# A change to a kernel

A Trainium2 kernel in Tile for eight cores. Each change is traced through the code before it is run; then its result is given, and at the end why.

## The inputs

From the reference program:

~~~python
kernel_name = 'mk_flamingo_gated_d1_seqx_r4_9298f4'
~~~

The reference program's inputs, by name, type and shape, before any split over the cores:

~~~text
x: bfloat16 [1, 2048, 256]
ctx_1024: bfloat16 [1, 1601, 256]
g_xattn: bfloat16 [1]
g_ffn: bfloat16 [1]
L0_xattn_Wq: bfloat16 [256, 256]
L0_xattn_bq: bfloat16 [256]
L0_xattn_Wk: bfloat16 [256, 256]
L0_xattn_bk: bfloat16 [256]
L0_xattn_Wv: bfloat16 [256, 256]
L0_xattn_bv: bfloat16 [256]
L0_xattn_Wo: bfloat16 [256, 256]
L0_xattn_bo: bfloat16 [256]
L0_ffn_router_weight: bfloat16 [8, 256]
L0_ffn_gate_up_proj: bfloat16 [8, 256, 256]
L0_ffn_down_proj: bfloat16 [8, 256, 128]
L0_ffn_shared_gate_w: bfloat16 [512, 256]
L0_ffn_shared_up_w: bfloat16 [512, 256]
L0_ffn_shared_down_w: bfloat16 [256, 512]
L0_ffn_shared_expert_gate_w: bfloat16 [1, 256]
~~~

## The kernel

This version passes the check below.

~~~python
import contextlib
import numpy as np
import concourse.bass as bass
import concourse.tile as tile
from concourse import mybir
from concourse.masks import make_identity
BF = mybir.dt.bfloat16
F32 = mybir.dt.float32
U32 = mybir.dt.uint32
ACT = mybir.ActivationFunctionType
ALU = mybir.AluOpType
ET = mybir.EngineType
NK = 1601
NKT = 13
H = 16
KCH = [(0, 256), (256, 768), (768, 1280), (1280, 1601)]
FILL0 = {
    1: [("k", 1, 0), ("k", 1, 1)],
    3: [("v", 0), ("v", 1)],
    5: [("k", 2, 0)],
    7: [("k", 2, 1), ("v", 2)],
    9: [("v", 3)],
    11: [("k", 3, 0), ("v", 4)],
    13: [("k", 3, 1)],
    15: [("v", 5), ("q0",)],
    17: [("v", 6), ("q1", 0)],
    19: [("q1", 1), ("late",)],
}
COLS = {"k": 1024, "v": 1024, "q0": 256, "q1": 256, "late": 32}
STEPS1 = {23: 1, 24: 1, 27: 1, 29: 2, 31: 2, 33: 2, 35: 1, 36: 1, 37: 1, 39: 2}
DEN_LO, DEN_HI = 1e-30, 1e30
WARM_HEAD = (5, 1, 2)
WARM_COLS = 1550
WARM_O = {20: 1, 22: 2, 23: 1, 25: 1, 26: 1, 41: 2}
WARM_END = 3
WARM_TAIL = (8, 2, 6, 4)
def input_shard_spec():
    return {"x": (None, ("core_a", "core_b", "hbm"), None)}
def kernel(tc, ins, outs):
    nc = tc.nc
    out = outs[0]
    x = ins["x"]
    ctx = ins["ctx_1024"]
    es = contextlib.ExitStack()
    with es:
        es.enter_context(tc.manual_schedule(engines={ET.Pool, ET.PE, ET.DVE, ET.Activation}))
        W = es.enter_context(tc.sbuf_pool(name="w", bufs=1))
        wk = es.enter_context(tc.sbuf_pool(name="wk", bufs=2))
        PP = es.enter_context(tc.sbuf_pool(name="pp", bufs=6))
        PO = es.enter_context(tc.psum_pool(name="po", bufs=2))
        ps_es = contextlib.ExitStack()
        PS = ps_es.enter_context(tc.psum_pool(name="ps", bufs=1))
        def wt(shape, dt, name):
            return W.tile(shape, dt, name=name)
        xs = wt([128, 2, 256], BF, "xs")
        nc.sync.dma_start(xs[:], x[0].rearrange("(t p) f -> p t f", p=128))
        wqk = wt([128, 2, 2, 256], BF, "wqk")
        nc.scalar.dma_start(wqk[:, 0], ins["L0_xattn_Wk"][:, :].rearrange("(a p) f -> p a f", p=128))
        nc.scalar.dma_start(wqk[:, 1], ins["L0_xattn_Wq"][:, :].rearrange("(a p) f -> p a f", p=128))
        WkT = wt([128, 2, 256], BF, "WkT")
        WqT = wt([128, 2, 256], BF, "WqT")
        WvT = wt([128, 2, 256], BF, "WvT")
        WoT = wt([128, 2, 272], BF, "WoT")
        ctxT = wt([128, 2, 1616], BF, "ctxT")
        WguT = wt([128, 2, 2048], BF, "WguT")
        WdT = wt([128, 1, 2048], BF, "WdT")
        WsgT = wt([128, 2, 512], BF, "WsgT")
        WsuT = wt([128, 2, 512], BF, "WsuT")
        WsdT = wt([128, 4, 256], BF, "WsdT")
        def tdma(dst, src):
            nc.sync.dma_start_transpose(dst, src)
        tdma(ctxT[:, :, 0:256], ctx[0, 0:256, :])
        tdma(ctxT[:, :, 256:768], ctx[0, 256:768, :])
        tdma(WvT[:], ins["L0_xattn_Wv"][:, :])
        tdma(ctxT[:, :, 768:1600], ctx[0, 768:1600, :])
        tdma(WoT[:, :, 0:256], ins["L0_xattn_Wo"][:, :])
        gu = ins["L0_ffn_gate_up_proj"][:, :, :].rearrange("e i h -> (e i) h")
        tdma(WsgT[:], ins["L0_ffn_shared_gate_w"][:, :])
        tdma(WsuT[:], ins["L0_ffn_shared_up_w"][:, :])
        tdma(WguT[:, :, 0:1024], gu[0:1024])
        tdma(WguT[:, :, 1024:2048], gu[1024:2048])
        tdma(WsdT[:], ins["L0_ffn_shared_down_w"][:, :])
        tdma(WdT[:], ins["L0_ffn_down_proj"][:, :, :].rearrange("e h i -> (e h) i"))
        zz = wt([128, 512], BF, "zz")
        nc.vector.memset(zz[:], 0.0)
        ones = wt([128, 1], BF, "ones")
        nc.vector.memset(ones[:], 1.0)
        nh = wt([128, 1], F32, "nh")
        nc.vector.memset(nh[:], -0.5)
        scr = wt([128, 2], F32, "scr")
        nc.scalar.activation(scr[:, 0:1], zz[:, 0:1], ACT.Exp)
        ident = wt([128, 128], BF, "ident")
        make_identity(nc, ident[:])
        iota = np.zeros((128, 20), np.float32)
        par = (np.arange(128) // 16) % 2
        iota[:, 0] = 0.25 * (par == 0)
        iota[:, 1] = 0.25 * (par == 1)
        iota[:, 2:10] = np.arange(8)[None, :]
        iota[:, 16:20] = np.arange(128)[:, None] // 32 == np.arange(4)[None, :]
        cst = wt([128, 20], F32, "cst")
        tab = nc.inline_tensor(iota)
        nc.gpsimd.dma_start(cst[:], tab[:])
        bcol = wt([128, 2, 2], BF, "bcol")
        nc.gpsimd.dma_start(bcol[:, 0, :], ins["L0_xattn_bk"][:].rearrange("(m p) -> p m", p=128))
        nc.gpsimd.dma_start(bcol[:, 1, :], ins["L0_xattn_bq"][:].rearrange("(m p) -> p m", p=128))
        gg = wt([128, 2], BF, "gg")
        nc.gpsimd.dma_start(gg[:, 0:1], ins["g_xattn"][:].partition_broadcast(128))
        def dummy(dst, n):
            nc.tensor.matmul(dst, zz[:, 0:128], zz[:, 0:n], start=True, stop=True)
        def rstd(dst, var):
            ve = wk.tile([128, 1], F32, name="ve")
            nc.vector.tensor_scalar(ve[:], var, 1e-5, None, ALU.add)
            nc.gpsimd.tensor_tensor(dst, ve[:], nh[:], ALU.pow)
        dS = PS.tile([128, 2, 512], F32, name="sB")
        for _ in range(WARM_HEAD[0]):
            dummy(dS[:, 0, :], 512)
        mv = wt([128, 2, 2], F32, "mv")
        rs = wt([128, 2], F32, "rs")
        for t in range(2):
            st = wk.tile([128, 6], F32, name="st")
            nc.vector.bn_stats(st[:], xs[:, t, :])
            nc.vector.bn_aggr(mv[:, t, :], st[:])
            rstd(rs[:, t:t + 1], mv[:, t, 1:2])
        def xnorm(t):
            xn = wk.tile([128, 256], BF, name="xn")
            nc.vector.tensor_scalar(xn[:], xs[:, t, :], mv[:, t, 0:1], rs[:, t:t + 1], ALU.subtract, ALU.mult)
            return xn
        for c in range(2):
            tp = PO.tile([128, 2, 128], BF, name="o")
            for a in range(2):
                nc.tensor.transpose(tp[:, a, :], wqk[:, 0, a, c * 128:(c + 1) * 128], ident[:])
            nc.scalar.copy(WkT[:, c, :].rearrange("p (a f) -> p a f", a=2), tp[:])
        bkq = wt([128, 2, 2], F32, "bkq")
        nc.gpsimd.tensor_copy(bkq[:], bcol[:])
        nc.gpsimd.dma_start(gg[:, 1:2], ins["g_ffn"][:].partition_broadcast(128))
        bvb = wt([128, 256], BF, "bvb")
        nc.gpsimd.dma_start(bvb[:], ins["L0_xattn_bv"][:].partition_broadcast(128))
        V = wt([128, NKT, H, 17], BF, "V")
        nc.gpsimd.memset(V[:, :, :, 16:17], 1.0)
        identf = wt([128, 128], F32, "identf")
        nc.gpsimd.tensor_copy(identf[:], ident[:])
        bob = wt([128, 256], BF, "bob")
        nc.gpsimd.dma_start(bob[:], ins["L0_xattn_bo"][:].partition_broadcast(128))
        wr = wt([16, 256], BF, "wr")
        nc.gpsimd.dma_start(wr[0:8, :], ins["L0_ffn_router_weight"][:, :])
        nc.gpsimd.dma_start(wr[8:9, :], ins["L0_ffn_shared_expert_gate_w"][:, :])
        nc.gpsimd.dma_start(
            ctxT[:, :, 1600:1601],
            ctx[0, 1600:1601, :].rearrange("o (c p) -> p c o", p=128),
        )
        KT = wt([128, 2, 1664], BF, "KT")
        tg = wt([128, 2], F32, "tg")
        bvt = wt([128, 256], F32, "bvt")
        def kproj_mm(ch, m, dst=None):
            k0, k1 = KCH[ch]
            kp = PO.tile([128, 512], F32, name="o") if dst is None else dst
            for c in range(2):
                nc.tensor.matmul(kp[:, 0:k1 - k0], WkT[:, c, m * 128:(m + 1) * 128], ctxT[:, c, k0:k1],
                                 start=(c == 0), stop=(c == 1))
            return kp
        def kproj_ev(kp, ch, m, eng="v"):
            k0, k1 = KCH[ch]
            if eng == "v":
                nc.vector.tensor_scalar(KT[:, m, k0:k1], kp[:, 0:k1 - k0], bkq[:, 0, m:m + 1], None, ALU.add)
            else:
                nc.scalar.activation(KT[:, m, k0:k1], kp[:, 0:k1 - k0], ACT.Identity, bias=bkq[:, 0, m:m + 1])
        def vproj(i):
            kts = [kt for kt in (2 * i, 2 * i + 1) if kt < NKT]
            n = min(128, NK - kts[0] * 128)
            w = len(kts)
            vp = PO.tile([128, 2, 256], F32, name="o")
            for a, kt in enumerate(kts):
                for c in range(2):
                    nc.tensor.matmul(vp[0:n, a, :], ctxT[:, c, kt * 128:kt * 128 + n], WvT[:, c, :],
                                     start=(c == 0), stop=(c == 1))
            nc.vector.scalar_tensor_tensor(
                V[0:n, kts[0]:kts[0] + w, :, 0:16],
                vp[0:n, 0:w, :].rearrange("p a (h d) -> p a h d", d=16), tg[0:n, 0:1],
                bvt[0:n, :].rearrange("p (h d) -> p h d", d=16).unsqueeze(1).to_broadcast([n, w, 16, 16]),
                ALU.mult, ALU.add)
        xnT = wt([128, 2, 256], BF, "xnT")
        Qb = wt([128, 2, 2, 256], BF, "Qb")
        def q_in(t, xn):
            tp = PO.tile([128, 2, 128], BF, name="o")
            for c in range(2):
                nc.tensor.transpose(tp[:, c, :], xn[:, c * 128:(c + 1) * 128], ident[:])
            nc.vector.tensor_copy(xnT[:, :, t * 128:(t + 1) * 128], tp[:])
        def q_mm(t, m):
            qp = PO.tile([128, 128], F32, name="o")
            for c in range(2):
                nc.tensor.matmul(qp[:], WqT[:, c, m * 128:(m + 1) * 128], xnT[:, c, t * 128:(t + 1) * 128],
                                 start=(c == 0), stop=(c == 1))
            return qp
        def q_ev(qp, t, m):
            ts = slice(t * 128, (t + 1) * 128)
            nc.vector.scalar_tensor_tensor(
                Qb[:, m, :, ts], qp[:].unsqueeze(1).to_broadcast([128, 2, 128]), bkq[:, 1, m:m + 1],
                cst[:, 0:2].unsqueeze(2).to_broadcast([128, 2, 128]), ALU.add, ALU.mult)
        for _ in range(WARM_HEAD[1]):
            dummy(dS[:, 0, :], 512)
        tq = PS.tile([128, 4, 128], BF, name="pv")
        for c in range(2):
            for a in range(2):
                nc.tensor.transpose(tq[:, 2 * c + a, :], wqk[:, 1, a, c * 128:(c + 1) * 128], ident[:])
        nc.scalar.copy(WqT[:].rearrange("p c (a f) -> p (c a) f", a=2), tq[:])
        q_in(0, xnorm(0))
        kk = PS.tile([128, 3, 512], F32, name="sA")
        for m in range(2):
            kproj_mm(0, m, kk[:, m, :])
        for m in range(2):
            kproj_ev(kk[:, m, :], 0, m, "s")
        for m in range(2):
            q_ev(q_mm(0, m), 0, m)
        for _ in range(WARM_HEAD[2]):
            dummy(dS[:, 0, :], 512)
        xn1 = xnorm(1)
        qg = wt([128, 2], F32, "qg")
        nc.scalar.activation(tg[:, 0:1], gg[:, 0:1], ACT.Tanh)
        def gates():
            nc.vector.tensor_scalar(bvt[:], bvb[:], tg[:, 0:1], None, ALU.mult)
            nc.scalar.activation(tg[:, 1:2], gg[:, 1:2], ACT.Tanh)
            for i, v in enumerate((0.25, 0.5)):
                nc.gpsimd.tensor_scalar(qg[:, i:i + 1], tg[:, 1:2], v, None, ALU.mult)
        xb = wt([128, 2, 256], F32, "xb")
        xbc = wt([128, 256], F32, "xbc")
        wos = wt([128, 2], F32, "wos")
        wrT = wt([128, 2, 9], F32, "wrT")
        def run_fill(u):
            if u[0] == "v":
                vproj(u[1])
            elif u[0] == "k":
                kproj_ev(kproj_mm(u[1], u[2]), u[1], u[2])
            elif u[0] == "q0":
                q_in(1, xn1)
            elif u[0] == "q1":
                q_ev(q_mm(1, u[1]), 1, u[1])
            else:
                for t in range(2):
                    nc.vector.scalar_tensor_tensor(xb[:, t, :], bob[:], tg[:, 0:1], xs[:, t, :], ALU.mult, ALU.add)
                st = wk.tile([128, 6], F32, name="st")
                nc.vector.bn_stats(st[:], xb[:, 1, :])
                mvb = wk.tile([128, 2], F32, name="mvb")
                nc.vector.bn_aggr(mvb[:], st[:])
                nc.vector.tensor_scalar(xbc[:], xb[:, 1, :], mvb[:, 0:1], None, ALU.subtract)
                nc.vector.reduce_sum(wos[:], WoT[:, :, 0:256], axis=mybir.AxisListType.X)
                nc.vector.tensor_scalar(WoT[:, :, 256:257], wos[:].unsqueeze(2), 1.0 / 256, None, ALU.mult)
                wp = PO.tile([128, 2, 16], BF, name="o")
                for c in range(2):
                    nc.tensor.transpose(wp[:, c, 0:9], wr[0:9, c * 128:(c + 1) * 128], ident[0:9, 0:9])
                nc.vector.tensor_copy(wrT[:], wp[:, :, 0:9])
        SZ = {"sA": 3, "sB": 2}
        def groups(tags, partial):
            full = [(kt, j) for kt in range(NKT - 1) for j in range(4)]
            part = [(NKT - 1, j) for j in range(4)]
            gs = []
            for k, tag in enumerate(tags):
                src, w = (part, 2) if k in partial else (full, SZ[tag])
                gs.append((tag, src[:w]))
                del src[:w]
            assert not full and not part
            return gs
        def emit_s(t, tag, g):
            n = min(128, NK - g[0][0] * 128)
            nb = len(g)
            S = PS.tile([128, SZ[tag], 512], F32, name=tag)
            for m in range(2):
                for b, (kt, j) in enumerate(g):
                    r = slice(32 * j, 32 * j + 32)
                    nc.tensor.matmul(
                        S[0:n, b, m * 256:(m + 1) * 256].rearrange("p (r q) -> p r q", r=2),
                        KT[r, m, kt * 128:kt * 128 + n],
                        Qb[r, m, :, t * 128:(t + 1) * 128], start=True, stop=True)
            P = PP.tile([128, 3, 512], BF, name="P")
            nc.scalar.activation(P[0:n, 0:nb, :], S[0:n, 0:nb, :], ACT.Exp)
            return P
        pvs = {}
        def emit_pv(t, g, P, first, last):
            if first:
                pvs[t] = PS.tile([128, 512], F32, name="pv")
            pv = pvs[t]
            k, tot = 0, 4 * len(g)
            for b, (kt, j) in enumerate(g):
                n = min(128, NK - kt * 128)
                for c4 in range(4):
                    h = (c4 // 2) * 8 + 2 * j + (c4 % 2)
                    nc.tensor.matmul(pv[:, h * 17:(h + 1) * 17], P[0:n, b, c4 * 128:(c4 + 1) * 128],
                                     V[0:n, kt, h, :], start=(first and k == 0),
                                     stop=(last and k == tot - 1), skip_group_check=True)
                    k += 1
        def warm_pv(t, k):
            for _ in range(k):
                nc.tensor.matmul(pvs[t][:, 272:512], zz[:, 0:128], zz[:, 0:240], start=False, stop=False,
                                 skip_group_check=True)
        mines = [wt([128, 256], BF, "mine0"), wt([128, 258], BF, "mine1")]
        cnt = wt([128, 2], F32, "cnt")
        def in_range(t, dn):
            ge = wk.tile([128, 16], F32, name="ge")
            nc.vector.tensor_scalar(ge[:], dn, DEN_LO, None, ALU.is_ge)
            ok = wk.tile([128, 16], F32, name="ok")
            nc.vector.scalar_tensor_tensor(ok[:], dn, DEN_HI, ge[:], ALU.is_le, ALU.mult)
            nc.vector.reduce_sum(cnt[:, t:t + 1], ok[:], axis=mybir.AxisListType.X)
            if t == 1:
                nc.vector.tensor_tensor(mines[1][:, 256:258], cnt[:, 0:1].to_broadcast([128, 2]),
                                        cnt[:, 1:2].to_broadcast([128, 2]), ALU.add)
        def ffn(pv, xbt, dst, tail, warm, t=None):
            sc = 1 if tail else 0
            pvv = pv[:, 0:272].rearrange("p (h e) -> p h e", e=17)
            den = wk.tile([128, 16], F32, name="den")
            rec = wk.tile([128, 16], F32, name="rec")
            nc.vector.reciprocal(rec[:], pvv[:, :, 16])
            att = wk.tile([128, 16, 16], F32, name="att")
            nc.vector.tensor_tensor(att[:], pvv[:, :, 0:16], rec[:].unsqueeze(2).to_broadcast([128, 16, 16]), ALU.mult)
            nc.vector.tensor_copy(den[:], pvv[:, :, 16])
            yield 0
            warm(0)
            af = att[:].rearrange("p h d -> p (h d)")
            tp = PO.tile([128, 2, 128], F32, name="o")
            for c in range(2):
                nc.tensor.transpose(tp[:, c, :], af[:, c * 128:(c + 1) * 128], identf[:])
            aH = wk.tile([128, 2, 128], BF, name="aH")
            aL = wk.tile([128, 2, 128], BF, name="aL")
            nc.vector.tensor_copy(aH[:], tp[:])
            nc.vector.tensor_tensor(aL[:], tp[:], aH[:], ALU.subtract)
            if t is not None:
                in_range(t, den[:])
            yield 256
            warm(1)
            wo = PO.tile([128, 256], F32, name="o")
            for k, a in enumerate((aH, aL)):
                for c in range(2):
                    nc.tensor.matmul(wo[:], a[:, c, :], WoT[:, c, 0:256], start=(k == 0 and c == 0),
                                     stop=(k == 1 and c == 1))
            x1 = wk.tile([128, 256], F32, name="x1")
            nc.vector.tensor_tensor(x1[:], wo[:], xbt, ALU.add)
            st = wk.tile([128, 6], F32, name="st")
            nc.vector.bn_stats(st[:], x1[:])
            mv2 = wk.tile([128, 2], F32, name="mv2")
            nc.vector.bn_aggr(mv2[:], st[:])
            rs2 = wk.tile([128, 1], F32, name="rs2")
            rstd(rs2[:], mv2[:, 1:2])
            xn2 = wk.tile([128, 256], BF, name="xn2")
            nc.vector.tensor_scalar(xn2[:], x1[:], mv2[:, 0:1], rs2[:], ALU.subtract, ALU.mult)
            xn2f = wk.tile([128, 256], F32, name="xn2f")
            nc.vector.tensor_scalar(xn2f[:], x1[:], mv2[:, 0:1], rs2[:], ALU.subtract, ALU.mult)
            yield 1024
            warm(2)
            tp2 = PO.tile([128, 2, 128], BF, name="o")
            for c in range(2):
                nc.tensor.transpose(tp2[:, c, :], xn2[:, c * 128:(c + 1) * 128], ident[:])
            xT = wk.tile([128, 2, 128], BF, name="xT")
            nc.vector.tensor_copy(xT[:], tp2[:])
            tp3 = PO.tile([128, 2, 128], F32, name="o")
            for c in range(2):
                nc.tensor.transpose(tp3[:, c, :], xn2f[:, c * 128:(c + 1) * 128], identf[:])
            xTf = wk.tile([128, 2, 128], F32, name="xTf")
            if tail:
                nc.scalar.copy(xTf[:], tp3[:])
            else:
                nc.vector.tensor_copy(xTf[:], tp3[:])
            yield 512
            actT = wk.tile([128, 12, 128], BF, name="actT")
            cwb = []
            wv = wk.tile([128, 1], F32, name="wv")
            x1s = wk.tile([128, 256], F32, name="x1s")
            lg = wk.tile([128, 2], F32, name="lg")
            mf = wk.tile([128, 2], F32, name="mf")
            th2 = wk.tile([128, 2], F32, name="th2")
            cwh = wk.tile([128, 8], BF, name="cwh")
            AB = wk.tile([128, 4, 8], F32, name="AB")
            def router_a():
                lp = PO.tile([128, 16], F32, name="o")
                for c in range(2):
                    nc.tensor.matmul(lp[:, 0:9], xTf[:, c, :], wrT[:, c, :], start=(c == 0), stop=(c == 1))
                mx = wk.tile([128, 8], F32, name="mx")
                mi = wk.tile([128, 8], U32, name="mi")
                nc.vector.max(mx[:], lp[:, 0:8])
                nc.vector.tensor_tensor(lg[:, 0:1], mx[:, 1:2], mx[:, 0:1], ALU.subtract)
                nc.vector.max_index(mi[:], mx[:], lp[:, 0:8])
                nc.vector.tensor_copy(lg[:, 1:2], lp[:, 8:9])
                nc.scalar.activation(th2[:], lg[:, 0:2], ACT.Tanh, scale=0.5)
                nc.vector.tensor_copy(mf[:], mi[:, 0:2])
                nc.vector.tensor_tensor(AB[:, 0:2, :], cst[:, 2:10].unsqueeze(1).to_broadcast([128, 2, 8]),
                                        mf[:].unsqueeze(2).to_broadcast([128, 2, 8]), ALU.is_equal)
                nc.vector.tensor_tensor(AB[:, 2, :], AB[:, 0, :], AB[:, 1, :], ALU.add)
                nc.vector.tensor_tensor(AB[:, 3, :], AB[:, 1, :], AB[:, 0, :], ALU.subtract)
            def router_b():
                nc.vector.scalar_tensor_tensor(cwh[:], AB[:, 3, :], th2[:, 0:1], AB[:, 2, :], ALU.mult, ALU.add)
                nc.vector.tensor_scalar(wv[:], th2[:, 1:2], 1.0, qg[:, sc:sc + 1], ALU.add, ALU.mult)
            def bcast(i):
                cb = PO.tile([128, 4, 128], F32, name="o")
                for k in range(4):
                    e = 4 * i + k
                    nc.tensor.matmul(cb[:, k, :], cwh[:, e:e + 1].to_broadcast([128, 128]), ident[:],
                                     start=True, stop=True)
                cwb.append(cb)
            def down(fs, ks, lo=0, hi=99):
                for n, k in enumerate(ks):
                    if not lo <= n < hi:
                        continue
                    rhs = WdT[:, 0, k * 256:(k + 1) * 256] if k < 8 else WsdT[:, k - 8, :]
                    nc.tensor.matmul(fs, actT[:, k, :], rhs, start=(n == 0), stop=(n == len(ks) - 1))
            if t is None:
                act = wk.tile([128, 12, 128], BF, name="act")
                def token_mm(w, o):
                    T = PO.tile([128, 512], F32, name="o")
                    for c in range(2):
                        nc.tensor.matmul(T[:], xT[:, c, :], w[:, c, o:o + 512], start=(c == 0), stop=(c == 1))
                    return T
                def glu(o, G, U, shp):
                    th = wk.tile([128, 512], BF, name="thx")
                    thv = th[:, 0:shp[0] * 128].rearrange("p (e f) -> p e f", f=128)
                    nc.scalar.activation(thv, G, ACT.Tanh, scale=0.5)
                    a = wk.tile([128, 4, 128], F32, name="a4")
                    nc.vector.scalar_tensor_tensor(a[:, 0:shp[0], :], thv, 1.0, G, ALU.add, ALU.mult)
                    nc.vector.tensor_tensor(o, a[:, 0:shp[0], :], U, ALU.mult)
                router_a()
                router_b()
                for p in range(4):
                    T = token_mm(WguT, p * 512)[:].rearrange("p (e g f) -> p e g f", e=2, g=2)
                    b2 = wk.tile([128, 2, 128], F32, name="b2")
                    glu(b2[:], T[:, :, 0, :], T[:, :, 1, :], (2,))
                    nc.vector.tensor_tensor(act[:, 2 * p:2 * p + 2, :], b2[:],
                                            cwh[:, 2 * p:2 * p + 2].unsqueeze(2).to_broadcast([128, 2, 128]), ALU.mult)
                G, U = token_mm(WsgT, 0), token_mm(WsuT, 0)
                glu(act[:, 8:12, :], G[:].rearrange("p (e f) -> p e f", f=128), U[:].rearrange("p (e f) -> p e f", f=128), (4,))
                for b in range(3):
                    T = PO.tile([128, 4, 128], BF, name="o")
                    for k in range(4):
                        nc.tensor.transpose(T[:, k, :], act[:, 4 * b + k, :], ident[:])
                    nc.vector.tensor_copy(actT[:, 4 * b:4 * b + 4, :], T[:])
                fs = PO.tile([128, 256], F32, name="o")
                down(fs[:], range(8, 12))
                nc.vector.scalar_tensor_tensor(x1s[:], fs[:], wv[:], x1[:], ALU.mult, ALU.add)
                fe = PO.tile([128, 256], F32, name="o")
                down(fe[:], range(8))
                nc.vector.scalar_tensor_tensor(dst, fe[:], qg[:, sc:sc + 1], x1s[:], ALU.mult, ALU.add)
            elif not tail:
                bx = wk.tile([128, 8, 128], F32, name="bx")
                def gu_unit(p):
                    T = PO.tile([128, 4, 128], F32, name="o")
                    if p < 4:
                        ws = [(WguT, (2 * p + i) * 256 + 128 * k) for k in range(2) for i in range(2)]
                    else:
                        ws = [(w, (p - 4) * 256 + 128 * i) for w in (WsgT, WsuT) for i in range(2)]
                    for s, (w, o) in enumerate(ws):
                        for c in range(2):
                            nc.tensor.matmul(T[:, s, :], w[:, c, o:o + 128], xT[:, c, :],
                                             start=(c == 0), stop=(c == 1))
                    a = wk.tile([128, 2, 128], F32, name="a")
                    th = wk.tile([128, 2, 128], BF, name="th")
                    nc.scalar.activation(th[:], T[:, 0:2, :], ACT.Tanh, scale=0.5)
                    nc.vector.scalar_tensor_tensor(a[:], th[:], 1.0, T[:, 0:2, :], ALU.add, ALU.mult)
                    o = actT[:, 2 * p:2 * p + 2, :] if p >= 4 else bx[:, 2 * p:2 * p + 2, :]
                    nc.vector.tensor_tensor(o, a[:], T[:, 2:4, :], ALU.mult)
                router_a()
                gu_unit(4)
                yield 1024
                router_b()
                gu_unit(5)
                yield 1024
                for p in range(4):
                    gu_unit(p)
                    yield 1024
                for i in range(2):
                    bcast(i)
                    nc.vector.tensor_tensor(actT[:, 4 * i:4 * i + 4, :], bx[:, 4 * i:4 * i + 4, :], cwb[i][:], ALU.mult)
                    yield 512
                fs = PO.tile([128, 256], F32, name="o")
                down(fs[:], range(8, 12))
                nc.vector.scalar_tensor_tensor(x1s[:], fs[:], wv[:], x1[:], ALU.mult, ALU.add)
                yield 1024
                fe = PO.tile([128, 256], F32, name="o")
                down(fe[:], range(8), 0, 4)
                yield 1024
                down(fe[:], range(8), 4, 8)
                nc.vector.scalar_tensor_tensor(dst, fe[:], qg[:, sc:sc + 1], x1s[:], ALU.mult, ALU.add)
        def tail_ffn(warm):
            pvv = pvs[1][:, 0:272].rearrange("p (h e) -> p h e", e=17)
            rec = wk.tile([128, 16], F32, name="rec")
            nc.vector.reciprocal(rec[:], pvv[:, :, 16])
            att = wk.tile([128, 16, 16], F32, name="att")
            for c in range(2):
                hs = slice(8 * c, 8 * c + 8)
                nc.vector.tensor_tensor(att[:, hs, :], pvv[:, hs, 0:16],
                                        rec[:, hs].unsqueeze(2).to_broadcast([128, 8, 16]), ALU.mult)
            den = wk.tile([128, 16], F32, name="den")
            nc.vector.tensor_copy(den[:], pvv[:, :, 16])
            yield
            warm(0)
            af = att[:].rearrange("p h d -> p (h d)")
            aH, aL, tps = [], [], []
            for c in range(2):
                tp = PO.tile([128, 128], F32, name="o")
                nc.tensor.transpose(tp[:], af[:, c * 128:(c + 1) * 128], identf[:])
                tps.append(tp)
                aH.append(wk.tile([128, 128], BF, name="aH%d" % c))
                aL.append(wk.tile([128, 128], BF, name="aL%d" % c))
            nc.vector.tensor_copy(aH[0][:], tps[0][:])
            nc.scalar.copy(aH[1][:], tps[1][:])
            for c in range(2):
                nc.vector.tensor_tensor(aL[c][:], tps[c][:], aH[c][:], ALU.subtract)
            warm(1)
            wo = PT.tile([128, 512], F32, name="g1")
            for k, (a, c) in enumerate(((aH, 0), (aL, 0), (aH, 1), (aL, 1))):
                nc.tensor.matmul(wo[:, 0:257], a[c][:], WoT[:, c, 0:257], start=(k == 0), stop=(k == 3))
            x1c = wk.tile([128, 256], F32, name="x1c")
            nc.vector.scalar_tensor_tensor(x1c[:], wo[:, 0:256], wo[:, 256:257], xbc[:], ALU.subtract, ALU.add)
            warm(2)
            xt = PT.tile([128, 2, 128], F32, name="u1")
            for c in range(2):
                nc.tensor.transpose(xt[:, c, :], x1c[:, c * 128:(c + 1) * 128], identf[:])
            st = wk.tile([128, 6], F32, name="st")
            nc.vector.bn_stats(st[:], x1c[:])
            mv2 = wk.tile([128, 2], F32, name="mv2")
            nc.vector.bn_aggr(mv2[:], st[:])
            rs2 = wk.tile([128, 1], F32, name="rs2")
            rstd(rs2[:], mv2[:, 1:2])
            xT = wk.tile([128, 2, 128], BF, name="xT")
            nc.scalar.copy(xT[:], xt[:])
            xTf = wk.tile([128, 2, 128], F32, name="xTf")
            nc.vector.tensor_copy(xTf[:], xt[:])
            warm(3)
            def token_mm(name, w, o):
                T = PT.tile([128, 512], F32, name=name)
                for c in range(2):
                    nc.tensor.matmul(T[:], xT[:, c, :], w[:, c, o:o + 512], start=(c == 0), stop=(c == 1))
                return T
            Gs = token_mm("g2", WsgT, 0)
            Us = token_mm("u2", WsuT, 0)
            lp = PO.tile([128, 16], F32, name="o")
            for c in range(2):
                nc.tensor.matmul(lp[:, 0:9], xTf[:, c, :], wrT[:, c, :], start=(c == 0), stop=(c == 1))
            Ts = [token_mm(("g0", "u0", "g1", "u1")[p], WguT, p * 512) for p in range(4)]
            x1 = wk.tile([128, 256], F32, name="x1")
            nc.vector.tensor_tensor(x1[:], wo[:, 0:256], xb[:, 1, :], ALU.add)
            in_range(1, den[:])
            mx = wk.tile([128, 8], F32, name="mx")
            mi = wk.tile([128, 8], U32, name="mi")
            lg = wk.tile([128, 2], F32, name="lg")
            mf = wk.tile([128, 2], F32, name="mf")
            th2 = wk.tile([128, 2], F32, name="th2")
            rsh = wk.tile([128, 1], F32, name="rsh")
            nc.gpsimd.tensor_scalar(rsh[:], rs2[:], 0.5, None, ALU.mult)
            nc.vector.max(mx[:], lp[:, 0:8])
            nc.vector.tensor_tensor(lg[:, 0:1], mx[:, 1:2], mx[:, 0:1], ALU.subtract)
            nc.vector.tensor_copy(lg[:, 1:2], lp[:, 8:9])
            nc.scalar.activation(th2[:], lg[:], ACT.Tanh, scale=rsh[:])
            nc.vector.max_index(mi[:], mx[:], lp[:, 0:8])
            nc.vector.tensor_copy(mf[:], mi[:, 0:2])
            AB = wk.tile([128, 4, 8], F32, name="AB")
            nc.vector.tensor_tensor(AB[:, 0:2, :], cst[:, 2:10].unsqueeze(1).to_broadcast([128, 2, 8]),
                                    mf[:].unsqueeze(2).to_broadcast([128, 2, 8]), ALU.is_equal)
            nc.vector.tensor_scalar(AB[:, 0:2, :], AB[:, 0:2, :], rs2[:], None, ALU.mult)
            nc.vector.tensor_tensor(AB[:, 2, :], AB[:, 0, :], AB[:, 1, :], ALU.add)
            nc.vector.tensor_tensor(AB[:, 3, :], AB[:, 1, :], AB[:, 0, :], ALU.subtract)
            cw = wk.tile([128, 9], F32, name="cw9")
            nc.vector.tensor_scalar(cw[:, 8:9], th2[:, 1:2], 1.0, rs2[:], ALU.add, ALU.mult)
            nc.vector.scalar_tensor_tensor(cw[:, 0:8], AB[:, 3, :], th2[:, 0:1], AB[:, 2, :], ALU.mult, ALU.add)
            act = wk.tile([128, 12, 128], BF, name="act")
            actT = wk.tile([128, 12, 128], BF, name="actT")
            a_s = wk.tile([128, 512], F32, name="a_s")
            nc.scalar.activation(a_s[:], Gs[:], ACT.Silu, scale=rs2[:])
            a_e = []
            for p in range(4):
                a = wk.tile([128, 2, 128], F32, name="a_e%d" % p)
                nc.scalar.activation(a[:], Ts[p][:].rearrange("p (e g f) -> p e g f", e=2, g=2)[:, :, 0, :], ACT.Silu,
                                     scale=rs2[:])
                a_e.append(a)
            nc.vector.scalar_tensor_tensor(act[:, 8:12, :].rearrange("p e f -> p (e f)"), Us[:], cw[:, 8:9], a_s[:],
                                           ALU.mult, ALU.mult)
            fe = PT.tile([128, 512], F32, name="g2")
            def flip(ks, eng):
                T = PO.tile([128, 4, 128], BF, name="o")
                for i, k in enumerate(ks):
                    nc.tensor.transpose(T[:, i, :], act[:, k, :], ident[:])
                n = len(ks)
                if eng == "v":
                    nc.vector.tensor_copy(actT[:, ks[0]:ks[0] + n, :], T[:, 0:n, :])
                else:
                    nc.scalar.copy(actT[:, ks[0]:ks[0] + n, :], T[:, 0:n, :])
            def down(ks, first, last):
                for k in ks:
                    rhs = WdT[:, 0, k * 256:(k + 1) * 256] if k < 8 else WsdT[:, k - 8, :]
                    nc.tensor.matmul(fe[:, 0:256], actT[:, k, :], rhs, start=(first and k == ks[0]),
                                     stop=(last and k == ks[-1]))
            def up(p):
                ac = wk.tile([128, 2, 128], F32, name="ac")
                nc.gpsimd.tensor_tensor(ac[:], a_e[p][:], cw[:, 2 * p:2 * p + 2].unsqueeze(2).to_broadcast([128, 2, 128]),
                                        ALU.mult)
                nc.vector.tensor_tensor(act[:, 2 * p:2 * p + 2, :],
                                        Ts[p][:].rearrange("p (e g f) -> p e g f", e=2, g=2)[:, :, 1, :], ac[:], ALU.mult)
            flip(range(8, 12), "s")
            up(0)
            up(1)
            flip(range(0, 4), "s")
            down(range(8, 12), True, False)
            up(2)
            flip(range(4, 6), "s")
            down(range(0, 4), False, False)
            up(3)
            flip(range(6, 8), "v")
            down(range(4, 6), False, False)
            down(range(6, 8), False, True)
            nc.vector.scalar_tensor_tensor(mines[1][:, 0:256], fe[:, 0:256], qg[:, 1:2], x1[:], ALU.mult, ALU.add)
        def send(t, src, dst, w):
            every = wt([128, 8, src.shape[1]], BF, "every%s" % t)
            with tc.collective(replica_groups=[list(range(8))], shared_outs=[every[:]], sems=1) as cc:
                (recv,) = cc.sems
                inc = cc.remote_dma_broadcast_einops(every[:], src[:], remote_sem=recv, repeat="R p f -> S p R f")
                cc.wait_inc(recv, inc, acquire=[every[:]])
            nc.sync.dma_start(dst, every[:, :, 0:w])
            return every
        orow = out[0].rearrange("(r t p) f -> t p r f", p=128, t=2)
        def attend_safe(qs, kx, vx):
            S = PX.tile([128, 2048], F32, name="sx")
            for k0 in range(0, NK, 512):
                k1 = min(k0 + 512, NK)
                nc.tensor.matmul(S[:, k0:k1], qs[:], kx[:, k0:k1], start=True, stop=True)
            nmx = wk.tile([128, 1], F32, name="nmx")
            nc.vector.reduce_max(nmx[:], S[:, 0:NK], axis=mybir.AxisListType.X, negate=True)
            Pq = wk.tile([128, 1664], BF, name="Pq")
            nc.scalar.activation(Pq[:, 0:NK], S[:, 0:NK], ACT.Exp, bias=nmx[:])
            Pk = wk.tile([128, NKT, 128], BF, name="Pk")
            for a, b in ((0, 8), (8, 12), (12, 13)):
                T = PX.tile([128, 8, 128], BF, name="tx")
                n = min(128, NK - a * 128)
                for kt in range(a, b):
                    nc.tensor.transpose(T[0:n, kt - a, :], Pq[:, kt * 128:kt * 128 + n], ident[:])
                nc.vector.tensor_copy(Pk[0:n, a:b, :], T[0:n, 0:b - a, :])
            pv = PX.tile([128, 17], F32, name="pvx")
            for kt in range(NKT):
                n = min(128, NK - kt * 128)
                nc.tensor.matmul(pv[:], Pk[0:n, kt, :], vx[0:n, kt, :], start=(kt == 0), stop=(kt == NKT - 1))
            return pv
        gs0 = groups(["sA", "sB"] * 10 + ["sA"], (19, 20))
        gs1 = groups(["sB", "sA"] * 10 + ["sB"], (18, 20))
        seq = [(0, tag, g) for tag, g in gs0] + [(1, tag, g) for tag, g in gs1]
        n0, n = len(gs0), len(seq)
        Ps = {}
        st8 = {"gen": None, "steps": 0, "pv": 0}
        def pv_step():
            i = st8["pv"]
            t, tag, g = seq[i]
            emit_pv(t, g, Ps[i], i in (0, n0), i in (n0 - 1, n - 1))
            st8["pv"] += 1
            if i == n0 - 1:
                st8["gen"] = ffn(pvs[0], xb[:, 0, :], mines[0][:], False, lambda k: None, 0)
                next(st8["gen"])
        def advance(k):
            cols = 0
            for _ in range(k):
                if st8["gen"] is None:
                    break
                try:
                    cols += next(st8["gen"])
                except StopIteration:
                    st8["gen"] = None
                    send(0, mines[0], orow[0], 256)
                    cols += 1024
            return cols
        for i, (t, tag, g) in enumerate(seq):
            Ps[i] = emit_s(t, tag, g)
            if i == 3:
                gates()
            cols = 0
            if (tag == "sB" and i >= 5) or i == n0 + 1:
                lim = i - 2
                if i == n0 + 2:
                    lim = -1
                while st8["pv"] <= lim:
                    pv_step()
            for u in FILL0.get(i, []):
                run_fill(u)
                k = COLS[u[0]]
                if u == ("v", 6):
                    k = 512
                elif u[0] == "k" and u[1] == 3:
                    k = 642
                cols += k
            cols += advance(STEPS1.get(i, 0))
            if i in WARM_O:
                wo = PO.tile([128, 512], F32, name="o")
                for _ in range(WARM_O[i]):
                    dummy(wo[:], 512)
                    cols += 512
            if tag == "sB" and 5 <= i and n0 not in (i - 1, i - 2, i - 4):
                warm_pv(seq[st8["pv"] - 1][0], min(2 if i == n0 else 9, -(-max(0, WARM_COLS - cols) // 240)))
        while st8["pv"] < n:
            if st8["pv"] == n - 1:
                wo = PO.tile([128, 512], F32, name="o")
                for _ in range(WARM_END):
                    dummy(wo[:, 0:256], 256)
            pv_step()
        nc.scalar.activation(scr[0:65, 1:2], Ps[n - 1][0:65, 0, 0:1], ACT.Silu)
        while st8["gen"] is not None:
            advance(1)
        warm_t = []
        def warm(k):
            if not warm_t:
                warm_t.append(PT.tile([128, 512], F32, name="u0"))
            for _ in range(WARM_TAIL[k]):
                dummy(warm_t[0][:, 0:128], 128)
        tail = tail_ffn(warm)
        next(tail)
        ps_es.close()
        pt_es = contextlib.ExitStack()
        PT = pt_es.enter_context(tc.psum_pool(name="pt", bufs=1, reuse_waits="tile"))
        for _ in tail:
            pass
        every1 = send(1, mines[1], orow[1], 256)
        fl = PT.tile([128, 512], F32, name="g2")
        nc.tensor.matmul(fl[0:1, 0:8], ones[:], every1[:, :, 256:257].rearrange("p r o -> p (r o)"), start=True, stop=True)
        tot = wt([1, 1], F32, "tot")
        nc.vector.reduce_sum(tot[:], fl[0:1, 0:8], axis=mybir.AxisListType.X)
        bad = wt([1, 1], mybir.dt.int32, "bad")
        nc.vector.tensor_scalar(bad[:], tot[:], float(8 * 256 * H), None, ALU.not_equal)
        pt_es.close()
        flag = nc.values_load(bad[0:1, 0:1], min_val=0, max_val=1)
        with tc.If(flag > 0, preferred_fallthrough_block=False):
            with tc.psum_pool(name="px", bufs=1) as PX:
                both = wt([128, 2, 256], BF, "both")
                acc = wt([128, 2, 2, 4, 2, 17], F32, "acc")
                Vv = V[:].rearrange("p k (m j r) e -> p k m j r e", m=2, r=2)
                with tc.For_i(0, 2) as m:
                    kx = wk.tile([128, 1664], BF, name="kx")
                    nc.vector.tensor_copy(kx[:, 0:NK], KT[:, bass.ds(m, 1), 0:NK].rearrange("p o k -> p (o k)"))
                    with tc.For_i(0, 2) as r:
                        with tc.For_i(0, 4) as j:
                            hm = wk.tile([128, 1], F32, name="hm")
                            nc.vector.tensor_copy(hm[:], cst[:, bass.ds(j + 16, 1)])
                            vx = wk.tile([128, NKT, 17], BF, name="vx")
                            for n, a, b in ((128, 0, 12), (NK - 1536, 12, 13)):
                                nc.vector.tensor_copy(
                                    vx[0:n, a:b, :],
                                    Vv[0:n, a:b, bass.ds(m, 1), bass.ds(j, 1), bass.ds(r, 1), :]
                                    .rearrange("p k o w u e -> p k (o w u e)"))
                            with tc.For_i(0, 2) as t:
                                qs = wk.tile([128, 128], BF, name="qs")
                                nc.vector.tensor_scalar(
                                    qs[:], Qb[:, bass.ds(m, 1), bass.ds(r, 1), bass.ds(t * 128, 128)]
                                    .rearrange("p o u q -> p (o u q)"), hm[:], None, ALU.mult)
                                pvx = attend_safe(qs, kx, vx)
                                nc.vector.tensor_copy(
                                    acc[:, bass.ds(t, 1), bass.ds(m, 1), bass.ds(j, 1), bass.ds(r, 1), :]
                                    .rearrange("p o u j w e -> p (o u j w e)"), pvx[:])
                with tc.For_i(0, 2) as t:
                    at = wk.tile([128, 272], F32, name="at")
                    nc.vector.tensor_copy(at[:], acc[:, bass.ds(t, 1)].rearrange("p o m j r e -> p (o m j r e)"))
                    xbt = wk.tile([128, 256], F32, name="xbt")
                    nc.vector.tensor_copy(xbt[:], xb[:, bass.ds(t, 1), :].rearrange("p o f -> p (o f)"))
                    mt = wk.tile([128, 256], BF, name="mt")
                    for _ in ffn(at, xbt[:], mt[:], False, lambda k: None):
                        pass
                    nc.vector.tensor_copy(both[:, bass.ds(t, 1), :].rearrange("p o f -> p (o f)"), mt[:])
                send(2, both[:].rearrange("p t f -> p (t f)"), out[0].rearrange("(r t p) f -> p r t f", p=128, t=2), 512)
~~~

## The check

Each version is built for the chip and then run in the instruction-level simulator with its race detector on. The run must end, and the outputs must be finite and agree with the reference within bounds. A version can fail by a data race, a semaphore race, a deadlock, NaN or inf, wrong values, a read of memory that it has not written, or a refusal by the build. The simulator fills memory that was never written with NaN and refuses most reads of bytes that still belong to an earlier tile. Tile gives a tile its slot at its first write; tiles of one tag take their slots in the order in which the code first writes them, while other ready work may be reordered; a deadlock over slots is found when the kernel is built.

## Change 1, to the kernel above

~~~diff
--- before.py
+++ after.py
@@ -29,6 +29,7 @@
 COLS = {"k": 1024, "v": 1024, "q0": 256, "q1": 256, "late": 32}
 STEPS1 = {23: 1, 24: 1, 27: 1, 29: 2, 31: 2, 33: 2, 35: 1, 36: 1, 37: 1, 39: 2}
 DEN_LO, DEN_HI = 1e-30, 1e30
+SPLIT = 2
 WARM_HEAD = (5, 1, 2)
 WARM_COLS = 1550
 WARM_O = {20: 1, 22: 2, 23: 1, 25: 1, 26: 1, 41: 2}
@@ -602,14 +603,20 @@
             down(range(4, 6), False, False)
             down(range(6, 8), False, True)
             nc.vector.scalar_tensor_tensor(mines[1][:, 0:256], fe[:, 0:256], qg[:, 1:2], x1[:], ALU.mult, ALU.add)
-        def send(t, src, dst, w):
-            every = wt([128, 8, src.shape[1]], BF, "every%s" % t)
-            with tc.collective(replica_groups=[list(range(8))], shared_outs=[every[:]], sems=1) as cc:
-                (recv,) = cc.sems
-                inc = cc.remote_dma_broadcast_einops(every[:], src[:], remote_sem=recv, repeat="R p f -> S p R f")
-                cc.wait_inc(recv, inc, acquire=[every[:]])
-            nc.sync.dma_start(dst, every[:, :, 0:w])
-            return every
+        def send(t, src, dst, w, parts=1):
+            f = src.shape[1]
+            q = 128 // parts
+            rows = [slice(i * q, i * q + q) for i in range(parts)]
+            got = [wt([128, 8, f], BF, "every%s_%d" % (t, i)) for i in range(parts)]
+            with tc.collective(replica_groups=[list(range(8))], shared_outs=[g[r] for g, r in zip(got, rows)],
+                               sems=parts) as cc:
+                incs = [cc.remote_dma_broadcast_einops(g[r], src[r], remote_sem=sem, repeat="R p f -> S p R f")
+                        for g, r, sem in zip(got, rows, cc.sems)]
+                for g, r, sem, inc in zip(got, rows, cc.sems, incs):
+                    cc.wait_inc(sem, inc, acquire=[g[r]])
+            for g, r in zip(got, rows):
+                nc.sync.dma_start(dst[r], g[r, :, 0:w])
+            return zip(got, rows)
         orow = out[0].rearrange("(r t p) f -> t p r f", p=128, t=2)
         def attend_safe(qs, kx, vx):
             S = PX.tile([128, 2048], F32, name="sx")
@@ -707,9 +714,11 @@
         PT = pt_es.enter_context(tc.psum_pool(name="pt", bufs=1, reuse_waits="tile"))
         for _ in tail:
             pass
-        every1 = send(1, mines[1], orow[1], 256)
+        every1 = send(1, mines[1], orow[1], 256, SPLIT)
         fl = PT.tile([128, 512], F32, name="g2")
-        nc.tensor.matmul(fl[0:1, 0:8], ones[:], every1[:, :, 256:257].rearrange("p r o -> p (r o)"), start=True, stop=True)
+        for g, r in every1:
+            nc.tensor.matmul(fl[0:1, 0:8], ones[r], g[r, :, 256:257].rearrange("p r o -> p (r o)"),
+                             start=(r.start == 0), stop=(r.stop == 128))
         tot = wt([1, 1], F32, "tot")
         nc.vector.reduce_sum(tot[:], fl[0:1, 0:8], axis=mybir.AxisListType.X)
         bad = wt([1, 1], mybir.dt.int32, "bad")
~~~

### Trace

1. The diff, hunk by hunk.
 - `SPLIT = 2` is a new constant.
 - `send` gains `parts`. It makes one `every%s_%d` tile and one semaphore per part, issues one remote broadcast per part on the rows `slice(i * q, i * q + q)`, waits per part, stores per part, and returns `zip(got, rows)`.
 - The tail call becomes `send(1, mines[1], orow[1], 256, SPLIT)`. The flag sum changes from one matmul over 128 partitions to one per part, all into `fl[0:1, 0:8]`, the tile tagged `g2` in `PT`.

2. Trips of `rows`. With `parts=1`, q = 128 and the only slice is 0:128, so sends 0 and 2 cover what they covered before. With `parts=2`, q = 64 and the slices are 0:64 and 64:128. Together they cover all 128 partitions once.

3. Shapes.
 - For send 1, `f = 258`, `got` is two tiles [128, 8, 258], `g[r]` is [64, 8, 258] and `src[r]` is [64, 258]. The pattern `"R p f -> S p R f"` names the same dimensions as before.
 - `dst[r]` cuts the p dimension of `orow[1]`, giving [64, 8, 256] against `g[r, :, 0:256]`.
 - For send 2, `src` is the view [128, 512] and `dst` has p first, so slicing 0:128 changes nothing.

4. Does any reader touch the unwritten half of a tile? `every1_0` receives only partitions 0:64 and `every1_1` only 64:128. The store reads `g[r, :, 0:w]` and the matmul reads `g[r, :, 256:257]`, with the same `r` that the broadcast wrote. On the source side, `mines[1][:, 256:258]` is written for t == 1 by the last `nc.vector.tensor_tensor` of `in_range`, and columns 0:256 by the last line of `tail_ffn`. No NaN enters here.

5. Can one part's wait be met by the other's arrivals? `zip(got, rows, cc.sems)` gives part 0 the first semaphore and part 1 the second, and each `cc.wait_inc(sem, inc, acquire=[g[r]])` uses its own increment count. The Trainium skill's "DMA: Bandwidth & Descriptors" warns against transfers in flight sharing a semaphore, and the two here do not. How the collective makes the peers ready is not in the printed lines, but both outputs are listed in `shared_outs`.

6. Is the returned zip already used up? The store loop builds its own `zip(got, rows)`. The returned one is fresh and is walked once, by `for g, r in every1`. Send 0's return value is dropped. The kernel-level names `g` and `r` are rebound, but the later `For_i` binds `r` again and no closure reads the outer ones.

7. Space. The growth is one tile of 8·258·2 = 4128 bytes per partition. A rough sum of the three pools gives about 80 KiB for `w`, 96 KiB for `wk` over two buffers and 18 KiB for `pp`. That is about 194 KiB against 208, so more than 5 KiB is left. This does not stop the build.

8. Slot of `fl`. The tag `g2` was last held by `fe`, whose last reader is the vector write to `mines[1][:, 0:256]`. That value feeds the broadcast whose arrival the matmuls need. The tile is [128, 512] F32, which is 2048 bytes, exactly one bank.

9. The two new matmuls by hand.
 - Trip 0: `ones[0:64]`, `g[0:64, :, 256:257]`, K = 64, N = 8, start = True, stop = False.
 - Trip 1: `ones[64:128]`, `g[64:128, ...]`, K = 64, N = 8, start = False, stop = True.
 - Arithmetic: trip 0 clears the bits and writes, trip 1 adds. If they run one after the other, the sum is that of all 128 partitions, so `float(8 * 256 * H)` is unchanged. The flags are right.

10. Where in the array do they run? The row position follows the operands' start partition: trip 0 sits at row 0 with 64 rows, trip 1 at row 64 with 64 rows. These are two different row tiles. Before the change, K = 128 took the whole array in one matmul.

11. What orders trip 1 behind trip 0? Both are on the PE queue, adjacent, and nothing on another engine sits between them. Trip 1 can carry a wait for part 1's arrival, but that says nothing about trip 0's completion. Once both parts have landed, they issue back to back. The skill's "TensorE: Matmul & The Clock Gate" states that matmuls on different row tiles run concurrently, starting about 4 ns apart. Their in-order start and end does not keep their streaming apart.

12. Do they share a bank? Both write `fl[0:1, 0:8]`: same bank, same quadrant, same 8 fp32 columns. The skill's "PSUM — Partial Sum Buffer" says different row tiles may not access one bank at the same time, that software must synchronise them, and that such writes raise the collision error at 4 or more columns. Here there are 8. Tile gives two TensorE instructions only queue order, which does not cover this case.

13. Does the older code do the same elsewhere? In `emit_s` the row slice `32 * j` goes with its own `b`, hence its own bank. Within one bank, only m = 0 and m = 1 of the same j write, so they share a row tile. For group [(0,0),(0,1),(0,2)], banks 0, 1, 2 take rows 0, 32, 64. In `vproj`, K is 128; in `emit_pv`, K is 128, or 65 from partition 0, and 65 rows exceed a 64-row tile. The flag sum is thus the first place where two row tiles meet in one bank with no reader between them.

14. Remaining places. `nc.vector.reduce_sum(tot[:], fl[0:1, 0:8], ...)` reads after both matmuls through a cross-engine dependency. The two output stores write disjoint partition ranges of `orow[1]`. Matmul operands start at partitions 0 and 64, which are legal starts, and both operands share the start.

15. Weighing. The split of the broadcast, semaphores and stores holds together, and the values would be right in serial order. The fault followed to its end is the pair of accumulating matmuls from row tiles 0 and 64 into one bank with only queue order between them. The forecast is a data race, reported as a PSUM conflict on `fl`. What doubt remains is whether the detector treats two writes of one queue as ordered, or whether part 1's wait happens to separate them.

Verdict before the run: it fails with a data race (chance of passing: 24 in 100).

### Result

The version failed with a data race.

~~~text
concourse.bass_interp.WorkerRaceCondition: Worker process crashed during simulation: 1 (exit code 1), 3 (exit code 1), 4 (exit code 1), 6 (exit code 1), 7 (exit code 1)
Worker 1 raised bass_rust.PsumBankConflict: PSUM bank conflict (core 0): PE WRITE(g2_1527) and the earlier PE WRITE(g2_1527) both use PSUM bank 5, partitions 0-31, and nothing orders them: the earlier instruction is PE instruction #1776 and engine PE is only synchronized with PE instructions through #1774. PSUM collision: two Tensor Engine matmuls from different row tiles (stationary operands at SBUF partitions 0 and 64, tiling mode 64x32) write the same PSUM bank quadrant (partitions 0-0 and 0-0) without ordering. The PE array runs different row tiles of one tiling mode concurrently; on trn2  [cut]
Prior Instruction I-1528 :  PE Matmult wait:S[DVE_88]>=116 out=[dt.float32@g2_1527_set:[[512, 1], [1, 8]]] in=[dt.bfloat16@every1_0_1517_set+256:[[2064, 64], [258, 8]], dt.bfloat16@ones_139_set:[[1, 64], [1, 1]]] start_tensor_calc=True stop_tensor_calc=False tile_size=(64, 32) tile_position=(0, 0) ldweights=False  update:S[PE_88]++1 layer=timed_kernel
Current Instruction I-1529 :  PE Matmult wait:S[DMAHOSTGEN0_88]>=32 out=[dt.float32@g2_1527_set:[[512, 1], [1, 8]]] in=[dt.bfloat16@every1_1_1518_set+132352:[[2064, 64], [258, 8]], dt.bfloat16@ones_139_set+64:[[1, 64], [1, 1]]] start_tensor_calc=False stop_tensor_calc=True tile_size=(64, 32) tile_position=(64, 0) ldweights=False  update:S[PE_88]++1 layer=timed_kernel
Prior Instruction Traceback:
File "kernel.py", line 720, in kernel
nc.tensor.matmul(fl[0:1, 0:8], ones[r], g[r, :, 256:257].rearrange("p r o -> p (r o)"),
~~~

## Trying a fix

Steps 11 and 12 found it: I-1528 and I-1529, tile positions (0, 0) and (64, 0), both write `fl` (`g2_1527`) in bank 5. The second knows PE only through #1774; the first is #1776. Gathering both count columns in SBUF leaves one K = 128 matmul.

~~~diff
--- before.py
+++ after.py
@@ -717,7 +717,8 @@
         every1 = send(1, mines[1], orow[1], 256, SPLIT)
         fl = PT.tile([128, 512], F32, name="g2")
+        cnts = wt([128, 8], BF, "cnts")
         for g, r in every1:
-            nc.tensor.matmul(fl[0:1, 0:8], ones[r], g[r, :, 256:257].rearrange("p r o -> p (r o)"),
-                             start=(r.start == 0), stop=(r.stop == 128))
+            nc.vector.tensor_copy(cnts[r], g[r, :, 256:257].rearrange("p r o -> p (r o)"))
+        nc.tensor.matmul(fl[0:1, 0:8], ones[:], cnts[:], start=True, stop=True)
         tot = wt([1, 1], F32, "tot")
         nc.vector.reduce_sum(tot[:], fl[0:1, 0:8], axis=mybir.AxisListType.X)
~~~

The only write to `fl` is now one matmul, so no second row tile meets it. Each copy reads the rows its own part received, and together they fill all 128 partitions of `cnts`. Counts up to 32 are exact in bf16, so the sum is unchanged. `cnts` takes 16 bytes per partition before padding. The remaining risk is a fault in the two-part broadcast hidden behind the first one. Chance of passing: 88 in 100.

The patched version passed the check.

The run confirms that the single K = 128 matmul closes the conflict and that the two-part broadcast and `cnts` hold in the simulator; the patched version was not run on a chip. The patch cures the fault. It gives up the matmul per part: the one matmul waits for both copies, as the full sum would anyway. A PSUM tile in its own bank for each part would also part the writes.

## Why change 1 failed

The deciding rule stands in the message and in the Trainium skill's "PSUM — Partial Sum Buffer": different row tiles may not access one bank at once, and software must order them. Before the change, one K = 128 matmul wrote `fl`, so there was no pair to order.

The hazard is real on a chip if the two matmuls overlap: the skill measured error 1004 for such writes at 4 or more fp32 columns, and here there are 8.

The trace in hindsight. The cause named is the real one. Steps 10 to 12 decided it, and they hold. Recounted: 8·258·2 = 4128 bytes, 8·256·16 = 32768, K = 64 twice, 2048 bytes for `fl`. Step 7's pool sums were rough estimates, and step 5 left the peers' readiness to unprinted lines. The failing run settles step 15's two doubts: the detector does not take queue order as enough here, and part 1's wait does not order the pair. The patched version passed with the split broadcast, semaphores and stores unchanged, which agrees with step 15's view of them.

To carry over. When one K = 128 matmul is split by partition range into an accumulating pair, work out each part's row tile from its operands' start partition. Different row tiles of one tiling mode writing one PSUM bank and quadrant need a wait or an explicit drain between them.
